# A change to a kernel

A Trainium2 kernel in raw Bass. Each change is traced through the code before it is run; then its result is given, and at the end why.

## The inputs

From the reference program:

~~~python
kernel_name = 'mk_flamingo_gated_d2_seqx_r8_d25e2c'
~~~

The reference program's inputs, by name, type and shape:

~~~text
x: float32 [8, 128, 256]
ctx_2048: float32 [8, 128, 256]
g_xattn: float32 [2]
g_ffn: float32 [2]
L0_xattn_ssm_kernel: float32 [16, 256]
L0_xattn_D: float32 [16]
L0_ffn_w_gate: float32 [256, 64]
L0_ffn_w_shared_up: float32 [256, 128]
L0_ffn_w_shared_down: float32 [64, 256]
L0_ffn_w_up: float32 [64, 256, 64]
L0_ffn_w_down: float32 [64, 32, 256]
L1_xattn_time_decay: float32 [256]
L1_xattn_time_first: float32 [256]
L1_ffn_gate_weight: float32 [8, 256]
L1_ffn_w_gate: float32 [8, 176, 256]
L1_ffn_w_up: float32 [8, 176, 256]
L1_ffn_w_down: float32 [8, 256, 176]
L1_ffn_w_shared_gate: float32 [352, 256]
L1_ffn_w_shared_up: float32 [352, 256]
L1_ffn_w_shared_down: float32 [256, 352]
~~~

## The kernel

This version passes the check below. Parts that the changes do not touch are left out, as marked.

~~~python
from contextlib import ExitStack
import concourse.bass as bass
from concourse import mybir
F32 = mybir.dt.float32
F32R = mybir.dt.float32r
BF16 = mybir.dt.bfloat16
U32 = mybir.dt.uint32
I32 = mybir.dt.int32
ALU = mybir.AluOpType
ACT = mybir.ActivationFunctionType
AX = mybir.AxisListType
P = 128
B, R, C = 8, 128, 256
NT = C // P
HEADS, HD = 16, 8
HG = 4
NHG = HEADS // HG
KW = HD * HD
BLK = NT * HG
LN_EPS = 1e-5
CF = 352
KT = (CF + P - 1) // P
CP = KT * P
E0, H0, TOP0, CAP0, HS0 = 64, 32, 6, 128, 64
ES0 = E0 + HS0 // H0
CH0 = ES0 * H0 // CF
CE0 = CF // H0
UW0 = CH0 * 2 * CF
NK0 = CH0 * KT
E1, H1, TOP1, HS1 = 8, 176, 2, 352
ES1 = E1 + HS1 // H1
CH1 = ES1 * H1 // CF
CE1 = CF // H1
# ... lines 34 to 47 stand in the diff
PIECES0 = (1, 2, 4, 5)
SPLITS0 = (0, 1, 3, 4)
RT0, RT1 = 11, 11
WK = 10
PK = 2
Y0 = 4
# ... lines 54 to 57 left out
def build(nc, small_d, x, ctx_t, ctx_rev, conv_pad, w0, w1, out):
    es = ExitStack()
    with es:
        def sb(name, shape, dt=F32, stack=es):
            return stack.enter_context(nc.sbuf_tensor(name, shape, dt))
        def pb(name, shape):
            return es.enter_context(nc.psum_tensor(name, shape, F32))
        def sem(name):
            return es.enter_context(nc.semaphore(name))
        small = sb("small", [P, SMALL])
        db = small[:, S_D:S_D + HEADS]
        gates_sb = small[:, S_GATE:S_GATE + 4]
        td = small[:, S_TD:S_TD + NT]
        fs = small[:, S_FS:S_FS + NT]
        wg0 = small[:, S_WG0:S_WG1].rearrange("p (t e) -> p t e", t=NT)
# ... lines 73 to 80 stand in the diff
        iota0 = sb("iota0", [P, E0])
        nhalf = sb("nhalf", [P, B])
        gt = sb("gt", [P, 4])
        tdc = sb("tdc", [P, NT])
# ... lines 85 to 94 left out
        xn = sb("xn", [P, C])
        a_stage = ExitStack()
        anti = sb("anti", [P, P], stack=a_stage)
        bstq = sb("bstq", [P, B, 6], stack=a_stage)
        mvq = sb("mvq", [P, B, 2], stack=a_stage)
        veq = sb("veq", [P, B], stack=a_stage)
        rsq = sb("rsq", [P, B], stack=a_stage)
        iota_i = sb("iota_i", [P, E0], I32, stack=a_stage)
        tz = sb("tz", [P, 2, HG, 2 * P], stack=a_stage)
        z = sb("z", [P, NT, HG, B * KW], stack=a_stage)
        qt = sb("qt", [P, NT, B, R], stack=a_stage)
        prod = sb("prod", [P, 4, B * KW], stack=a_stage)
# ... lines 107 to 115 stand in the diff
        av = sb("av", [P, CF])
        hw = sb("hw", [P, 2, CP])
        hT_hi = sb("hT_hi", [P, 2, CP], F32R)
        hT_lo = sb("hT_lo", [P, 2, CP], F32R)
# ... lines 120 to 123 left out
        xn2 = sb("xn2", [P, C])
        yt = xn2[:, :].rearrange("p (t r) -> p t r", t=NT)
        eq = sb("eq", [P, TOP0, E0])
        xT = sb("xT", [P, NT, R])
        xT_hi = sb("xT_hi", [P, 2, NT, R], F32R)
# ... lines 129 to 144 left out
        ve2 = sb("ve2", [P, 1])
        rs2 = sb("rs2", [P, 1])
        U = [pb(f"U{i}", [P, 2, 512]) for i in range(2)]
        HT = [pb(f"HT{i}", [P, 512]) for i in range(2)]
# ... lines 149 to 155 stand in the diff
        def up0(low, t, a, b):
            return (w0_hi, w0_lo)[low][:, t * UW0 + a:t * UW0 + b]
        def up1(low, t, a, b):
            return (w1u_hi, w1u_lo)[low][:, t * UW1 + a:t * UW1 + b]
        def down0(low, k):
            return (w0_hi, w0_lo)[low][:, NT * UW0 + k * C:NT * UW0 + (k + 1) * C]
        def down1_at(k):
            return (k // DPR) * UW0 + (k % DPR) * C
        def down1(low, k):
            return (w0_hi, w0_lo)[low][:, down1_at(k):down1_at(k) + C]
# ... lines 166 to 173 stand in the diff
        s0_hi, s0_lo = sem("s0_hi"), sem("s0_lo")
# ... lines 175 to 181 stand in the diff
        ln_step, var_ok, rstd_ok, xn_ok = sem("ln_step"), sem("var_ok"), sem("rstd_ok"), sem("xn_ok")
        xT_ps, xT_ok, xT_hi_ok, xT_lo_ok = sem("xT_ps"), sem("xT_ok"), sem("xT_hi_ok"), sem("xT_lo_ok")
        lg_ps, nmx_ok, exp_ok, route, mask_ok = sem("lg_ps"), sem("nmx_ok"), sem("exp_ok"), sem("route"), sem("mask_ok")
        pos_ps, g_ok, run_ok = sem("pos_ps"), sem("g_ok"), sem("run_ok")
        up_ps, sil_ok, av_ok, hw_ok = sem("up_ps"), sem("sil_ok"), sem("av_ok"), sem("hw_ok")
        hT_ps, hT_hi_ok, hT_lo_ok, down_ps = sem("hT_ps"), sem("hT_hi_ok"), sem("hT_lo_ok"), sem("down_ps")
        x2_ok, x4_ok, pad_ok, hpad_ok = sem("x2_ok"), sem("x4_ok"), sem("pad_ok"), sem("hpad_ok")
        ln2_step, var2_ok, rstd2_ok, xn2_ok = sem("ln2_step"), sem("var2_ok"), sem("rstd2_ok"), sem("xn2_ok")
# ... lines 190 to 195 stand in the diff
            return t[:, bass.ds(b, 1)].rearrange("p o c -> p (o c)")
        def ctx_of(b):
            if isinstance(b, int):
                return ct[:, :, b, :]
            return ct[:, :, bass.ds(b, 1), :].rearrange("p t o r -> p t (o r)")
        @block.sync
        def _(sp):
# ... lines 203 to 241 stand in the diff
            sp.wait_ge(out_done, 16 * B)
        @block.gpsimd
        def _(pool):
            pool.memset(ident[:], 0.0).then_inc(memset_ok, 1)
            pool.memset(anti[:], 0.0).then_inc(memset_ok, 1)
            pool.memset(tri[:], 1.0).then_inc(memset_ok, 1)
            pool.memset(ones[:], 1.0).then_inc(const_ok, 1)
            pool.memset(nhalf[:], -0.5).then_inc(const_ok, 1)
            pool.iota(iota_i[:], [[1, E0]], base=0, channel_multiplier=0).then_inc(iota_ok, 1)
            pool.wait_ge(memset_ok, 3)
            pool.affine_select(out=ident[:], in_=ident[:], compare_op=ALU.not_equal, fill=1.0, base=0,
                               pattern=[[-1, P]], channel_multiplier=1).then_inc(const_ok, 1)
            pool.affine_select(out=anti[:], in_=anti[:], compare_op=ALU.not_equal, fill=1.0, base=-(P - 1),
                               pattern=[[1, P]], channel_multiplier=1).then_inc(const_ok, 1)
# ... lines 256 to 285 stand in the diff
            def rstd2(b):
                pool.wait_ge(var2_ok, b + 1)
                pool.tensor_tensor(rs2[:], ve2[:], nhalf[:, 0:1], ALU.pow).then_inc(rstd2_ok, 1)
            def xT_low(n, par):
                pool.wait_ge(xT_hi_ok, n + 1)
                pool.tensor_tensor(xT_lo[:, par], xT[:], xT_hi[:, par].bitcast(F32), ALU.subtract)\
                    .then_inc(xT_lo_ok, 1)
            def weigh(q, par, weights, width):
                pool.wait_ge(av_ok, q + 1)
                if not (isinstance(q, int) and q < 2):
                    pool.wait_ge(hT_ps, q - 1)
                experts = CF // width
                pool.tensor_tensor(hw[:, par, 0:CF].rearrange("p (e h) -> p e h", e=experts),
                                   av[:].rearrange("p (e h) -> p e h", e=experts),
                                   weights.unsqueeze(2).to_broadcast([P, experts, width]), ALU.mult)\
                    .then_inc(hw_ok, 1)
            def weigh0(q, c, par):
# ... lines 303 to 312 stand in the diff
                pool.wait_ge(ek_ok, b + 1)
                pool.tensor_tensor(ev[:], ek[:], ctx_of(b), ALU.mult).then_inc(ev_ok, 1)
            def scaled_sum(b, s, count):
                pool.wait_ge(wk, WK * b + count)
                pool.tensor_tensor(s[:, :, 0:R], s[:, :, 0:R], c1[:].unsqueeze(2).to_broadcast([P, NT, R]),
                                   ALU.mult).then_inc(pk, 1)
            def divided(b):
                pool.wait_ge(kT_ps, b + 1)
                pool.sem_inc(passed_pool, 1)
                pool.tensor_copy(yt[:, :, 0:1], ctx_of(b)[:, :, 0:1]).then_inc(y_ok, 1)
                pool.wait_ge(wk, WK * b + WK)
                pool.tensor_tensor(yt[:, :, 1:R], ev[:, :, 1:R], ek[:, :, 1:R], ALU.mult).then_inc(y_ok, 1)
# ... lines 325 to 335 stand in the diff
                        if not first:
                            rstd2(b - 1)
                        rstd(b + 1)
# ... lines 339 to 342 left out
                    if k == CH0 - LAG:
# ... lines 344 to 346 left out
                    (weigh1 if last and c < LAG else weigh0)(q + k, c, tile_par)
                    if k == 2 and not first:
                        own_terms(b - 1)
# ... lines 350 to 367 stand in the diff
                    step0(2 * i + (k + 1), 1 - k, False, False)
            step0(B - 1, 1, False, True)
            def step1(b, par, first, last):
                q = CH1 * b + (Q1 + LAG)
                for k in range(CH1 if not last else CH1 - LAG):
# ... lines 373 to 382 left out
                    if k == CH1 - LAG:
                        pool.wait_ge(g_ok, b + (B + 2))
                    weigh1(q + k, (k + LAG) % CH1, par if k < CH1 - LAG else 1 - par)
                    if k == 1 and first:
                        own_terms(B - 1)
                    if first:
                        for m in DOWNS1[k]:
                            low_down1(m)
# ... lines 391 to 393 left out
            with pool.Fori(0, (B - 2) // 2) as i:
# ... lines 395 to 398 left out
        def _(act):
            act.wait_ge(small_in, 16)
            act.activation(gt[:], gates_sb, ACT.Tanh).then_inc(setup_act, 1)
# ... lines 402 to 405 left out
            act.activation(c1[:], umax[:], ACT.Exp, scale=-1.0).then_inc(setup_act, 1)
            act.activation(c2[:], umin[:], ACT.Exp).then_inc(setup_act, 1)
            for b in range(B):
# ... lines 409 to 424 stand in the diff
            def exp1(b):
                act.wait_ge(nmx_ok, b + 1)
                act.activation(es0[:, 0:E1], LG1, ACT.Exp, bias=nmx[:, 0:1]).then_inc(exp_ok, 1)
            def ek_of(b):
                act.wait_ge(kT_ps, b + 1)
                act.activation(ek[:].rearrange("p t r -> p (t r)"), TURN, ACT.Exp).then_inc(ek_ok, 1)
            def silu(q, par):
                act.wait_ge(up_ps, q + 1)
                if not (isinstance(q, int) and q == 0):
                    act.wait_ge(av_ok, q)
                act.activation(sil[:], U[par][:, 0, 0:CF], ACT.Silu).then_inc(sil_ok, 1)
            def high(q, par):
                act.wait_ge(hT_ps, q + 1)
# ... lines 438 to 464 stand in the diff
                        else:
                            exp0(b + 1)
                        if not first:
                            ek_of(b - 1)
            turned(0, 0)
            exp0(0)
# ... lines 471 to 478 stand in the diff
                    step0(2 * i + (k + 1), 1 - k, False, False)
            step0(B - 1, 1, False, True)
            def step1(b, par, first, last):
                q = CH1 * b + (Q1 + LAG)
                for k in range(CH1 if not last else CH1 - LAG):
                    upar = (CH1 * par + LAG + k) % 2
# ... lines 485 to 488 left out
                    if first:
                        for m in DOWNS1[k]:
                            split_down1(m)
# ... lines 492 to 500 left out
            with act.Fori(0, (B - 2) // 2) as i:
# ... lines 502 to 505 left out
        def _(pe):
            def turn(dst, src):
                return pe.transpose(dst, src, ident[:])
            pe.wait_ge(const_ok, 5)
            def q_turn(b):
                pe.wait_ge(qn_ok, b + 1)
                if b >= 4:
                    pe.wait_ge(qT_ok, b - 3)
# ... lines 514 to 549 stand in the diff
            def logits(n, w, dst):
                pe.wait_ge(xT_ok, n + 1)
                if not (isinstance(n, int) and n == 0):
                    pe.wait_ge(exp_ok, n)
                for t in range(NT):
                    mm = pe.matmul(dst, xT[:, t, :], w[:, t, :], start=(t == 0), stop=(t == NT - 1))
                mm.then_inc(lg_ps, 1)
            def places(b):
                pe.wait_ge(mask_ok, b + 1)
                pe.wait_ge(run_ok, b + 1)
                pe.matmul(PS, tri[:], maskb[:], start=True, stop=False)
                pe.matmul(PS, ones[:], run[:], start=False, stop=True).then_inc(pos_ps, 1)
# ... lines 562 to 572 stand in the diff
                                       start=(i == 0), stop=(i == len(parts) - 1))
                mm.then_inc(up_ps, 1)
            def turn_h(q, par):
                pe.wait_ge(hw_ok, q + 1)
                if not (isinstance(q, int) and q < 2):
                    pe.wait_ge(hT_lo_ok, q - 1)
                for k in range(KT):
# ... lines 580 to 597 stand in the diff
            def yT(b):
                pe.wait_ge(y_ok, 2 * b + 2)
                for t in range(NT):
                    mm = turn(TURN[:, t * P:(t + 1) * P], yt[:, t, :])
                mm.then_inc(yT_ps, 1)
            def step0(b, par, first, last):
                q = CH0 * b + LAG
                for k in range(CH0):
                    c = (k + LAG) % CH0
                    if k < CH0 - LAG:
                        up(q + k, b, par, c, c % 2, up0)
                    elif last:
                        if c == 0:
                            pe.wait_ge(s1_lo, NU1)
# ... lines 612 to 617 left out
                    down(q + (k - LAG), (c + 1) % 2, k, CH0, down0, (x2_ok, b) if k == 0 and not first else None)
# ... lines 619 to 622 left out
                    if k == CH0 - LAG and not last:
                        places(b + 1)
                if not first:
# ... lines 626 to 632 stand in the diff
                    places(0)
            turn_h(0, 0)
            step0(0, 0, True, False)
            with pe.Fori(0, (B - 2) // 2) as i:
# ... lines 637 to 639 left out
            def step1(b, par, first, last):
                q = CH1 * b + (Q1 + LAG)
                for k in range(CH1 if not last else CH1 - LAG):
                    c, own = (k + LAG) % CH1, k < CH1 - LAG
                    upar = (CH1 * par + LAG + k) % 2
                    up(q + k, b + (B if own else B + 1), par if own else 1 - par, c, upar, up1)
# ... lines 646 to 648 left out
                    if first:
                        pe.wait_ge(s1_lo, NU1 + KT * (k + 1))
                    down(q + (k - LAG), 1 - upar, k, CH1, down1,
# ... lines 652 to 660 left out
            with pe.Fori(0, (B - 2) // 2) as i:
# ... lines 662 to 664 left out
            for c in range(CH1 - LAG, CH1):
                q = Q_END - CH1 + c
                if c < CH1 - 1:
                    turn_h(q + 1, (q + 1) % 2)
                down(q, q % 2, c, CH1, down1)
        @block.vector
        def _(dve):
# ... lines 672 to 681 left out
            dve.sem_inc(prod_ok, Y0)
            def z_of(hg, h):
                rows = cr[:, 0, :, bass.ds(hg * (HG * HD) + h * HD, HD)]
                dve.tensor_tensor(z[:, 0, h, :].rearrange("p (b i j) -> p b i j", b=B, i=HD),
                                  rows.unsqueeze(3).to_broadcast([P, B, HD, HD]),
                                  rows.unsqueeze(2).to_broadcast([P, B, HD, HD]), ALU.mult).then_inc(z_dve, 1)
            def tap_0(hg, h):
                block0 = dyn(tz[:, :, h, 0:P], hg % 2 if isinstance(hg, int) else hg & 1)
                dve.scalar_tensor_tensor(out=block0, in0=anti[:], scalar=db[:, bass.ds(hg * HG + h, 1)],
                                         in1=block0, op0=ALU.mult, op1=ALU.add).then_inc(toep_ok, 1)
# ... lines 692 to 701 stand in the diff
            dve.wait_ge(qstep, B)
            for b in range(B):
# ... lines 704 to 709 stand in the diff
                                  ALU.subtract, ALU.mult).then_inc(qn_ok, 1)
            dve.wait_ge(qT_ok, B)
            def sum_rows(hg, k):
                h, t = k // NT, k % NT
                dve.wait_ge(prod_ok, BLK * hg + (k + 1 + Y0))
                dve.tensor_reduce(oc[:, t, :, bass.ds(hg * (HG * HD) + h * HD, HD)],
                                  prod[:, k % 4, :].rearrange("p (b i j) -> p b j i", b=B, i=HD),
                                  AX.X, ALU.add).then_inc(oc_ok, 1)
            def step(hg, last):
                for k in range(BLK):
                    h, t = k // NT, k % NT
                    dve.wait_ge(conv_ps, BLK * hg + (k + 1))
                    if k >= 4:
                        dve.wait_ge(oc_ok, BLK * hg + (k - 3))
                    q = qt[:, t, :, bass.ds(hg * (HG * HD) + h * HD, HD)]
                    dve.tensor_tensor(prod[:, k % 4, :].rearrange("p (b i j) -> p b i j", b=B, i=HD),
                                      Y[k % Y0].rearrange("p (b i j) -> p b i j", b=B, i=HD),
                                      q.unsqueeze(3).to_broadcast([P, B, HD, HD]), ALU.mult)\
                        .then_inc(prod_ok, 1)
# ... lines 729 to 735 stand in the diff
                sum_rows(hg, BLK - 1)
                dve.wait_ge(oc_ok, BLK * (hg + 1))
            with dve.Fori(0, NHG - 1) as hg:
                step(hg, False)
            step(NHG - 1, True)
            def tile_of(b):
                return dyn(xs, b)
# ... lines 743 to 748 left out
            def normed(n, b):
                if not (isinstance(n, int) and n == 0):
                    dve.wait_ge(xT_ps, n)
                dve.wait_ge(rstd_ok, n + 1)
                dve.tensor_scalar(xn[:], tile_of(b), mv[:, 0:1], rs[:, 0:1], ALU.subtract, ALU.mult)\
# ... lines 754 to 760 stand in the diff
            stats(0, 0, x1_ok, 1)
            add_conv(1)
            add_conv(2)
# ... lines 764 to 770 left out
            dve.memset(hw[:, :, CF:CP], 0.0).then_inc(pad_ok, 1)
            dve.wait_ge(pad_ok, 4)
            def best(top, experts, at):
                after(dve.max(v8[:], sc[:, 0:experts]), route, at + 1)
                after(dve.max_index(i8[:], v8[:], sc[:, 0:experts]), route, at + 2)
                after(dve.tensor_copy(f8[:], i8[:]), route, at + 3)
                dve.tensor_tensor(eq[:, 0:top, 0:experts],
                                  iota0[:, 0:experts].unsqueeze(1).to_broadcast([P, top, experts]),
                                  f8[:, 0:top].unsqueeze(2).to_broadcast([P, top, experts]),
                                  ALU.is_equal).then_inc(route, 1)
            def chosen(top, experts, at):
                dve.wait_ge(route, at + 4)
                after(dve.tensor_reduce(mask[:, 0:experts], eq[:, 0:top, 0:experts].rearrange("p k e -> p e k"),
                                        AX.X, ALU.add), route, at + 5)
            def route0(b):
                at = RT0 * b
                dve.wait_ge(exp_ok, b + 1)
                after(dve.tensor_scalar(sc[:], es0[:], 1.0, None, ALU.add), route, at + 1)
                after(dve.reciprocal(sc[:], sc[:]), route, at + 2)
                best(TOP0, E0, at + 2)
# ... lines 791 to 793 left out
            def scores0(b):
                at = RT0 * b + 7
                dve.tensor_tensor(msc[:], mask[:], sc[:], ALU.mult).then_inc(route, 1)
                dve.tensor_reduce(den[:], v8[:, 0:TOP0], AX.X, ALU.add).then_inc(route, 1)
                dve.wait_ge(route, at + 2)
                dve.reciprocal(rden[:], den[:]).then_inc(route, 1)
            def weights0(b, par):
                at = RT0 * b + 10
                dve.wait_ge(pos_ps, b + 1)
                if not (isinstance(b, int) and b == 0):
                    dve.wait_ge(hw_ok, CH0 * b - CH0 + 1)
                dve.wait_ge(route, at)
                after(dve.scalar_tensor_tensor(out=g[:, par, 0:E0], in0=PS, scalar=float(CAP0), in1=msc[:],
                                               op0=ALU.is_lt, op1=ALU.mult), route, at + 1)
                dve.tensor_scalar(g[:, par, 0:E0], g[:, par, 0:E0], rden[:, 0:1], None, ALU.mult).then_inc(g_ok, 1)
# ... lines 809 to 812 left out
            def route1(b):
                at = RT1 * b + RT0 * B
                dve.wait_ge(exp_ok, b + (B + 1))
                after(dve.tensor_reduce(den[:], es0[:, 0:E1], AX.X, ALU.add), route, at + 1)
                after(dve.reciprocal(rden[:], den[:]), route, at + 2)
                after(dve.tensor_scalar(sc[:, 0:E1], es0[:, 0:E1], rden[:, 0:1], None, ALU.mult), route, at + 3)
                best(TOP1, E1, at + 3)
            def weights1(b, par):
                at = RT1 * b + RT0 * B
                chosen(TOP1, E1, at + 3)
                dve.tensor_tensor(msc[:, 0:E1], mask[:, 0:E1], sc[:, 0:E1], ALU.mult).then_inc(route, 1)
                dve.tensor_reduce(den[:], v8[:, 0:TOP1], AX.X, ALU.add).then_inc(route, 1)
                dve.wait_ge(route, at + 10)
                after(dve.reciprocal(rden[:], den[:]), route, at + 11)
                dve.tensor_scalar(g1[:, par, 0:E1], msc[:, 0:E1], rden[:, 0:1], None, ALU.mult).then_inc(g_ok, 1)
            def act_of(q, par):
                dve.wait_ge(sil_ok, q + 1)
                if not (isinstance(q, int) and q == 0):
                    dve.wait_ge(hw_ok, q)
                dve.tensor_tensor(av[:], sil[:], U[par][:, 1, 0:CF], ALU.mult).then_inc(av_ok, 1)
            def low(q, par):
                dve.wait_ge(hT_hi_ok, q + 1)
                dve.tensor_tensor(hT_lo[:, par], HT[par][:, 0:CP], hT_hi[:, par].bitcast(F32), ALU.subtract)\
                    .then_inc(hT_lo_ok, 1)
            def add(q, b, gate, done):
                dve.wait_ge(down_ps, q)
                dve.scalar_tensor_tensor(out=tile_of(b), in0=DN[:, 0:C], scalar=gt[:, gate:gate + 1],
                                         in1=tile_of(b), op0=ALU.mult, op1=ALU.add).then_inc(done, 1)
# ... lines 841 to 847 left out
            def normed2(b):
                dve.wait_ge(rstd2_ok, b + 1)
                dve.tensor_scalar(xn2[:], tile_of(b), mv2[:, 0:1], rs2[:, 0:1], ALU.subtract, ALU.mult)\
                    .then_inc(xn2_ok, 1)
            def scan(b, dst, src, ready):
                dve.wait_ge(*ready)
                for t in range(NT):
                    dve.tensor_tensor_scan(dst[:, t, 1:R + 1], dc[:, t:t + 1].to_broadcast([P, R]),
                                           src[:, t, :], 0.0, ALU.mult, ALU.add).then_inc(wk, 1)
            def with_own(b, own, s, count):
                dve.wait_ge(pk, PK * b + count)
                for t in range(NT):
                    dve.scalar_tensor_tensor(out=own[:, t, :], in0=own[:, t, :], scalar=c2[:, t:t + 1],
                                             in1=s[:, t, 0:R], op0=ALU.mult, op1=ALU.add).then_inc(wk, 1)
# ... lines 862 to 864 left out
            def add_y(b):
                dve.wait_ge(yT_ps, b + 1)
                dve.scalar_tensor_tensor(out=tile_of(b), in0=TURN, scalar=gt[:, 1:2],
                                         in1=tile_of(b), op0=ALU.mult, op1=ALU.add).then_inc(x3_ok, 1)
            def step0(b, par, first, last):
                q = CH0 * b + LAG
                def act(k):
                    act_of(q + k, (k + LAG) % 2)
                def low_of(k):
                    low(q + (k - 2), (k + LAG) % 2)
# ... lines 875 to 879 left out
                else:
                    stats(b + 1, b + 1, x1_ok, B)
# ... lines 882 to 929 left out
            low(0, 0)
            step0(0, 0, True, False)
            with dve.Fori(0, (B - 2) // 2) as i:
# ... lines 933 to 935 left out
            def step1(b, par, first, last):
                q = CH1 * b + (Q1 + LAG)
                last_b = B - 1
                def act(k):
                    act_of(q + k, (CH1 * par + LAG + k) % 2)
                def low_of(k):
                    low(q + (k - 2), (CH1 * par + LAG + k) % 2)
# ... lines 943 to 982 left out
            with dve.Fori(0, (B - 2) // 2) as i:
# ... lines 984 to 986 left out
_SHAPE = (B, R, C)
def kernel(x, ctx_2048, g_xattn, g_ffn, L0_xattn_ssm_kernel, L0_xattn_D, L0_ffn_w_gate, L0_ffn_w_shared_up,
# ... lines 989 to 997 left out
    def rows_first(a):
        return a.reshape(-1, P, C).transpose(1, 0, 2).reshape(P, -1)
    x = np.asarray(x)
    ctx = np.asarray(ctx_2048).transpose(2, 0, 1).reshape(NT, P, B, R)
    ctx_t = ctx.transpose(1, 0, 2, 3)
# ... lines 1003 to 1005 left out
    def gate_value(gate, value, chunks):
        both = np.stack([gate.reshape(C, chunks, CF), value.reshape(C, chunks, CF)], axis=2)
        return channels_first(both.reshape(C, -1))
    def padded_rows(w, chunks):
        w = np.concatenate([w.reshape(chunks, CF, C), np.zeros((chunks, CP - CF, C), f32)], axis=1)
        return rows_first(w)
    up0, sh0 = np.asarray(L0_ffn_w_up), np.asarray(L0_ffn_w_shared_up)
    w0 = np.concatenate([
        gate_value(np.concatenate([up0[:, :, :H0].transpose(1, 0, 2).reshape(C, -1), sh0[:, HS0:]], axis=1),
                   np.concatenate([up0[:, :, H0:].transpose(1, 0, 2).reshape(C, -1), sh0[:, :HS0]], axis=1), CH0),
        padded_rows(np.concatenate([np.asarray(L0_ffn_w_down).reshape(-1, C), np.asarray(L0_ffn_w_shared_down)]), CH0),
    ], axis=1)
    gate1 = np.concatenate([np.asarray(L1_ffn_w_gate).reshape(-1, C), np.asarray(L1_ffn_w_shared_gate)]).T
    value1 = np.concatenate([np.asarray(L1_ffn_w_up).reshape(-1, C), np.asarray(L1_ffn_w_shared_up)]).T
    down1 = np.concatenate([np.asarray(L1_ffn_w_down).transpose(0, 2, 1).reshape(-1, C),
                            np.asarray(L1_ffn_w_shared_down).T])
    w1 = np.concatenate([gate_value(gate1, value1, CH1), padded_rows(down1, CH1)], axis=1)
# ... lines 1023 to 1029 left out
    arrays = {"small": small, "x": x, "ctx_t": ctx_t, "ctx_rev": ctx_rev, "conv_pad": conv_pad, "w0": w0, "w1": w1}
# ... lines 1031 to 1037 left out
~~~

## The check

Each version is built for the chip and then run in the instruction-level simulator with its race detector on. The run must end, and the outputs must be finite and agree with the reference within bounds. A version can fail by a data race, a semaphore race, a deadlock, NaN or inf, wrong values, a read of memory that it has not written, or a refusal by the build. The simulator fills memory that was never written with NaN and refuses most reads of bytes that still belong to an earlier tile.

## Change 1, to the kernel above

~~~diff
--- before.py
+++ after.py
@@ -34,14 +34,20 @@
 UW1 = CH1 * 2 * CF
 NK1 = CH1 * KT
 Q1 = CH0 * B
-SL = 4
-PC0 = (NT * UW0 + NK0 * C) // (NHG * SL)
-PCU1 = NT * UW1 // (SL * B)
-NU1 = SL * B
-PCD1 = C
+L0 = 4
+W0 = NT * UW0 + NK0 * C
+NP0 = 16
+PC0 = W0 // NP0
+NPZ, NPL = 2, 3
+GR1 = 4
+NU1 = GR1 * B
+PCU1 = NT * UW1 // NU1
 ND1 = NK1
-DPR = (UW0 // 2) // C
+DPR = 3 * KT
+D1_OVER = -(-DPR * C // (2 * CF))
 DP0 = ND1 - 2 * KT
+DOWNS0 = [list(range(a, b)) for a, b in ((0, 0), (0, 0), (0, 2), (2, 4), (4, 6), (6, DP0))]
+Z0_POOL = (1, 2, 3)
 LAG = 3
 Q_END = Q1 + CH1 * B
 DOWNS1 = [list(range(DP0 + a, DP0 + b)) for a, b in ((0, 2), (2, 2), (2, 4), (4, ND1 - DP0), (0, 0))]
@@ -73,8 +79,10 @@
         wg1 = small[:, S_WG1:SMALL].rearrange("p (t e) -> p t e", t=NT)
         xs = sb("xs", [P, B, C])
         w0_hi = sb("w0_hi", [P, NT * UW0 + NK0 * C], F32R)
-        w0_lo = sb("w0_lo", [P, NT * UW0 + NK0 * C], F32R)
-        stage1 = sb("stage1", [P, SL, PCD1])
+        w0_in_place = ExitStack()
+        w0_raw = sb("w0_raw", [P, W0], stack=w0_in_place)
+        w0_in_place.close()
+        w0_lo = sb("w0_lo", [P, W0], F32R)
         ident = sb("ident", [P, P])
         tri = sb("tri", [P, P], BF16)
         ones = sb("ones", [P, P], BF16)
@@ -107,9 +115,11 @@
         oc = sb("oc", [P, NT, B, R], stack=a_stage)
         cr = sb("cr", [P, NT, B, R], stack=a_stage)
         qn = oc[:].rearrange("p t b r -> p (t b r)").rearrange("p (b c) -> p b c", b=B)
-        stage0 = sb("stage0", [P, SL, PC0], stack=a_stage)
         a_stage.close()
         w1u_hi = sb("w1u_hi", [P, NT * UW1], F32R)
+        w1_in_place = ExitStack()
+        w1_raw = sb("w1_raw", [P, NT * UW1], stack=w1_in_place)
+        w1_in_place.close()
         w1u_lo = sb("w1u_lo", [P, NT * UW1], F32R)
         ct = sb("ct", [P, NT, B, R])
         sil = sb("sil", [P, CF])
@@ -149,7 +159,7 @@
         DN = pb("DN", [P, 512])
         M0 = pb("M0", [P, 512])
         Y = [U[0][:, 0, :], U[0][:, 1, :], U[1][:, 0, :], U[1][:, 1, :]]
-        M = [M0, HT[0], HT[1], DN]
+        M = [M0, HT[0], HT[1], DN] + Y
         TURN, LG, PS = M0[:, 0:C], M0[:, C:C + E0], M0[:, C + E0:C + 2 * E0]
         g1 = g[:, :, E0 - E1:E0 - E1 + ES1]
         LG1 = M0[:, C:C + E1]
@@ -166,8 +176,9 @@
         ctx_in = [sem(f"ctx_in{i}") for i in range(NT)]
         x_in, small_in, ct_in, out_done = sem("x_in"), sem("small_in"), sem("ct_in"), sem("out_done")
         toep0_in, toep_in = sem("toep0_in"), sem("toep_in")
-        stage0_in = [sem(f"stage0_in{i}") for i in range(SL)]
-        stage1_in = [sem(f"stage1_in{i}") for i in range(SL)]
+        w0_in = [sem(f"w0_in{i}") for i in range(L0)]
+        w1_in = [sem(f"w1_in{i}") for i in range(L0)]
+        down1_in = [sem(f"down1_in{j}") for j in range(CH1)]
         memset_ok, const_ok, iota_ok = sem("memset_ok"), sem("const_ok"), sem("iota_ok")
         passed_dve, passed_pool = sem("passed_dve"), sem("passed_pool")
         setup_dve, setup_act = sem("setup_dve"), sem("setup_act")
@@ -175,7 +186,7 @@
         s1_hi, s1_lo = sem("s1_hi"), sem("s1_lo")
         qstep, qvar_ok, qrstd_ok, qn_ok = sem("qstep"), sem("qvar_ok"), sem("qrstd_ok"), sem("qn_ok")
         qT_ps, qT_ok = sem("qT_ps"), sem("qT_ok")
-        toep_ok, z_dve, z_pool = sem("toep_ok"), sem("z_dve"), sem("z_pool")
+        toep_ok, z_dve, z_pool, z0_pool = sem("toep_ok"), sem("z_dve"), sem("z_pool"), sem("z0_pool")
         conv_ps, oc_ok = sem("conv_ps"), sem("oc_ok")
         prod_ok = sem("prod_ok")
         oT_ps, x1_ok = sem("oT_ps"), sem("x1_ok")
@@ -190,6 +201,9 @@
         kT_ps, ek_ok, ev_ok, wk, pk = sem("kT_ps"), sem("ek_ok"), sem("ev_ok"), sem("wk"), sem("pk")
         y_ok, yT_ps, x3_ok = sem("y_ok"), sem("yT_ps"), sem("x3_ok")
         block = es.enter_context(nc.Block())
+        def z_dve_count(hg, h):
+            own = [i for i in range(HG) if i not in Z0_POOL]
+            return HG + len(own) * (hg - 1) + own.index(h) + 1 if hg else h + 1
         def dyn(t, b):
             if isinstance(b, int):
                 return t[:, b]
@@ -203,39 +217,30 @@
             def toeplitz(hg, signal):
                 src = bass.AP(conv_pad.tensor, hg * (HG * 3 * P), [[1, P], [3 * P, HG], [1, 2 * P]])
                 sp.dma_start(tz[:, hg % 2], src).then_inc(signal, 16)
-            def pieces0(grp):
-                for k in range(SL):
-                    if grp > 0:
-                        sp.wait_ge(s0_lo, SL * (grp - 1) + k + 1)
-                    at = (grp * SL + k) * PC0
-                    sp.dma_start(stage0[:, k, :], w0[:, at:at + PC0]).then_inc(stage0_in[k], 16)
             sp.dma_start(small[:], small_d).then_inc(small_in, 16)
             sp.dma_start(cr[:, 0], ctx_rev[:, 0]).then_inc(ctx_in[0], 16)
+            sp.dma_start(xs[:], x.rearrange("b r c -> r b c")).then_inc(x_in, 16)
             toeplitz(0, toep0_in)
             sp.dma_start(cr[:, 1], ctx_rev[:, 1]).then_inc(ctx_in[1], 16)
-            sp.dma_start(xs[:], x.rearrange("b r c -> r b c")).then_inc(x_in, 16)
             toeplitz(1, toep_in)
-            pieces0(0)
+            for i in range(L0):
+                part = slice(i * W0 // L0, (i + 1) * W0 // L0)
+                sp.dma_start(w0_raw[:, part], w0[:, part]).then_inc(w0_in[i], 16)
             for hg in range(2, NHG):
-                pieces0(hg - 1)
                 sp.wait_ge(toep_in, 16 * (hg - 1))
                 sp.wait_ge(conv_ps, BLK * (hg - 1))
                 toeplitz(hg, toep_in)
-            pieces0(NHG - 1)
             sp.wait_ge(x1_ok, B)
-            sp.wait_ge(s0_lo, NHG * SL)
-            def piece1(k, at, width):
-                sp.dma_start(stage1[:, k, 0:width], w1[:, bass.ds(at, width)]).then_inc(stage1_in[k], 16)
-            for k in range(SL):
-                piece1(k, k * PCU1, PCU1)
-            sp.dma_start(ct[:], ctx_t).then_inc(ct_in, 16)
-            with sp.Fori(1, B) as i:
-                for k in range(SL):
-                    sp.wait_ge(s1_lo, SL * i + (k + 1 - SL))
-                    piece1(k, (SL * i + k) * PCU1, PCU1)
-            for m in range(ND1):
-                sp.wait_ge(s1_lo, NU1 + m + 1 - SL)
-                piece1(m % SL, NT * UW1 + m * PCD1, PCD1)
+            for i in range(L0):
+                part = slice(i * NT * UW1 // L0, (i + 1) * NT * UW1 // L0)
+                sp.dma_start(w1_raw[:, part], w1[:, part]).then_inc(w1_in[i], 16)
+                if i == 0:
+                    sp.dma_start(ct[:], ctx_t).then_inc(ct_in, 16)
+            sp.wait_ge(up_ps, CH0 * (B - 1) + D1_OVER)
+            for j in range(CH1):
+                at, n = down1_at(KT * j), KT * C
+                sp.dma_start(w0_raw[:, at:at + n], w1[:, NT * UW1 + j * n:NT * UW1 + (j + 1) * n])\
+                    .then_inc(down1_in[j], 16)
             with sp.Fori(0, B) as b:
                 sp.wait_ge(x4_ok, b + 1)
                 sp.dma_start(out[bass.ds(b, 1)].rearrange("b r c -> r (b c)"), dyn(xs, b)).then_inc(out_done, 16)
@@ -256,30 +261,32 @@
             pool.affine_select(out=tri[:], in_=tri[:], compare_op=ALU.is_gt, fill=0.0, base=0,
                                pattern=[[1, P]], channel_multiplier=-1).then_inc(const_ok, 1)
             pool.wait_ge(const_ok, 5)
-            def z_of(hg, h):
-                rows = cr[:, 1, :, bass.ds(hg * (HG * HD) + h * HD, HD)]
-                pool.tensor_tensor(z[:, 1, h, :].rearrange("p (b i j) -> p b i j", b=B, i=HD),
+            def z_of(t, hg, h, signal):
+                rows = cr[:, t, :, bass.ds(hg * (HG * HD) + h * HD, HD)]
+                pool.tensor_tensor(z[:, t, h, :].rearrange("p (b i j) -> p b i j", b=B, i=HD),
                                    rows.unsqueeze(3).to_broadcast([P, B, HD, HD]),
-                                   rows.unsqueeze(2).to_broadcast([P, B, HD, HD]), ALU.mult).then_inc(z_pool, 1)
-            def low0(m, k):
+                                   rows.unsqueeze(2).to_broadcast([P, B, HD, HD]), ALU.mult).then_inc(signal, 1)
+            def low0(m):
                 pool.wait_ge(s0_hi, m + 1)
                 at = bass.ds(m * PC0, PC0)
-                pool.tensor_tensor(w0_lo[:, at], stage0[:, k, :], w0_hi[:, at].bitcast(F32),
+                pool.tensor_tensor(w0_lo[:, at], w0_raw[:, at], w0_hi[:, at].bitcast(F32),
                                    ALU.subtract).then_inc(s0_lo, 1)
-            pool.wait_ge(ctx_in[1], 16)
-            z_of(0, 0)
-            z_of(0, 1)
             pool.wait_ge(qvar_ok, 1)
             pool.tensor_tensor(rsq[:], veq[:], nhalf[:], ALU.pow).then_inc(qrstd_ok, 1)
-            z_of(0, 2)
-            z_of(0, 3)
+            pool.wait_ge(ctx_in[1], 16)
+            pool.wait_ge(ctx_in[0], 16)
+            for h in range(HG):
+                z_of(1, 0, h, z_pool)
             with pool.Fori(0, NHG - 1) as hg:
                 for h in range(HG):
-                    low0(SL * hg + h, h)
                     pool.wait_ge(conv_ps, BLK * hg + NT * (h + 1))
-                    z_of(hg + 1, h)
-            for k in range(SL):
-                low0(SL * (NHG - 1) + k, k)
+                    z_of(1, hg + 1, h, z_pool)
+                    if h in Z0_POOL:
+                        z_of(0, hg + 1, h, z0_pool)
+                    if h < NPZ:
+                        low0(NPZ * hg + h)
+            for m in range(NPZ * (NHG - 1), NP0):
+                low0(m)
             def rstd(n):
                 pool.wait_ge(var_ok, n + 1)
                 pool.tensor_tensor(rs[:], ve[:], nhalf[:, 0:1], ALU.pow).then_inc(rstd_ok, 1)
@@ -303,10 +310,10 @@
                 weigh(q, c % 2, g[:, par, c * CE0:(c + 1) * CE0], H0)
             def weigh1(q, c, par):
                 weigh(q, (CH1 * par + c) % 2, g1[:, par, c * CE1:(c + 1) * CE1], H1)
-            def low_up1(m, k):
+            def low_up1(m):
                 pool.wait_ge(s1_hi, m + 1)
                 at = bass.ds(m * PCU1, PCU1)
-                pool.tensor_tensor(w1u_lo[:, at], stage1[:, k, 0:PCU1], w1u_hi[:, at].bitcast(F32),
+                pool.tensor_tensor(w1u_lo[:, at], w1_raw[:, at], w1u_hi[:, at].bitcast(F32),
                                    ALU.subtract).then_inc(s1_lo, 1)
             def own_terms(b):
                 pool.wait_ge(ct_in, 16)
@@ -325,11 +332,10 @@
             def low_down1(k):
                 pool.wait_ge(s1_hi, NU1 + k + 1)
                 at = down1_at(k)
-                pool.tensor_tensor(w0_lo[:, at:at + C], stage1[:, k % SL, :], w0_hi[:, at:at + C].bitcast(F32),
+                pool.tensor_tensor(w0_lo[:, at:at + C], w0_raw[:, at:at + C], w0_hi[:, at:at + C].bitcast(F32),
                                    ALU.subtract).then_inc(s1_lo, 1)
             def step0(b, par, first, last):
                 q = CH0 * b + LAG
-                downs = iter(range(DP0))
                 for k in range(CH0):
                     c, tile_par = (k + LAG) % CH0, par if k < CH0 - LAG else 1 - par
                     if k == 0:
@@ -350,18 +356,17 @@
                     if k == 3 and not first:
                         scaled_sum(b - 1, sa, 4)
                     if last:
-                        for m in range(2 if k < 3 else 1):
-                            low_down1(next(downs))
+                        for m in DOWNS0[k]:
+                            low_down1(m)
                     elif k in PIECES0:
-                        j = PIECES0.index(k)
-                        low_up1(SL * b + (SL + j), j)
+                        low_up1(GR1 * b + (GR1 + PIECES0.index(k)))
             rstd(0)
             xT_low(0, 0)
             pool.wait_ge(g_ok, 1)
             for c in range(LAG):
                 weigh0(c, c, 0)
-            for j in range(SL):
-                low_up1(j, j)
+            for m in range(GR1):
+                low_up1(m)
             step0(0, 0, True, False)
             with pool.Fori(0, (B - 2) // 2) as i:
                 for k in range(2):
@@ -409,16 +414,15 @@
                 act.wait_ge(qT_ps, b + 1)
                 act.activation(qt[:, :, b, :], M[b % 4][:, 0:C].rearrange("p (t r) -> p t r", t=NT),
                                ACT.Copy).then_inc(qT_ok, 1)
-            with act.Fori(0, NHG) as grp:
-                for k in range(SL):
-                    act.wait_ge(stage0_in[k], 16 * (grp + 1))
-                    act.activation(w0_hi[:, bass.ds((grp * SL + k) * PC0, PC0)], stage0[:, k, :],
-                                   ACT.Copy).then_inc(s0_hi, 1)
+            for i in range(L0):
+                act.wait_ge(w0_in[i], 16)
+                for m in range(i * NP0 // L0, (i + 1) * NP0 // L0):
+                    at = slice(m * PC0, (m + 1) * PC0)
+                    act.activation(w0_hi[:, at], w0_raw[:, at], ACT.Copy).then_inc(s0_hi, 1)
             def turned(n, par):
                 act.wait_ge(xT_ps, n + 1)
                 act.activation(xT[:].rearrange("p t r -> p (t r)"), TURN, ACT.Copy).then_inc(xT_ok, 1)
-                act.wait_ge(xT_ok, n + 1)
-                act.activation(xT_hi[:, par], xT[:], ACT.Copy).then_inc(xT_hi_ok, 1)
+                act.activation(xT_hi[:, par].rearrange("p t r -> p (t r)"), TURN, ACT.Copy).then_inc(xT_hi_ok, 1)
             def exp0(b):
                 act.wait_ge(lg_ps, b + 1)
                 act.activation(es0[:], LG, ACT.Exp, scale=-1.0).then_inc(exp_ok, 1)
@@ -438,27 +442,26 @@
                 if not (isinstance(q, int) and q < 2):
                     act.wait_ge(down_ps, q - 1)
                 act.activation(hT_hi[:, par], HT[par][:, 0:CP], ACT.Copy).then_inc(hT_hi_ok, 1)
-            def split_up1(group, j):
-                act.wait_ge(stage1_in[j], 16 * (group + 1))
-                act.activation(w1u_hi[:, bass.ds((SL * group + j) * PCU1, PCU1)], stage1[:, j, 0:PCU1], ACT.Copy)\
-                    .then_inc(s1_hi, 1)
+            def split_up1(m):
+                at = bass.ds(m * PCU1, PCU1)
+                act.activation(w1u_hi[:, at], w1_raw[:, at], ACT.Copy).then_inc(s1_hi, 1)
             def split_down1(k):
-                act.wait_ge(stage1_in[k % SL], 16 * (B + k // SL + 1))
-                act.activation(w0_hi[:, down1_at(k):down1_at(k) + C], stage1[:, k % SL, :], ACT.Copy)\
-                    .then_inc(s1_hi, 1)
+                if k % KT == 0:
+                    act.wait_ge(down1_in[k // KT], 16)
+                at = down1_at(k)
+                act.activation(w0_hi[:, at:at + C], w0_raw[:, at:at + C], ACT.Copy).then_inc(s1_hi, 1)
             def step0(b, par, first, last):
                 q = CH0 * b + LAG
-                downs = iter(range(DP0))
                 for k in range(CH0):
                     silu(q + k, (k + LAG) % 2)
                     high(q + (k - 2), (k + LAG) % 2)
                     if k == 1:
                         turned(b + 1, 1 - par)
                     if last:
-                        for m in range(2 if k < 3 else 1):
-                            split_down1(next(downs))
+                        for m in DOWNS0[k]:
+                            split_down1(m)
                     elif k in SPLITS0:
-                        split_up1(b + 1, SPLITS0.index(k))
+                        split_up1(GR1 * b + (GR1 + SPLITS0.index(k)))
                     if k == 1:
                         if last:
                             exp1(0)
@@ -471,8 +474,10 @@
             for c in range(LAG):
                 silu(c, c % 2)
             high(0, 0)
-            for j in range(SL):
-                split_up1(0, j)
+            for i in range(L0):
+                act.wait_ge(w1_in[i], 16)
+            for m in range(GR1):
+                split_up1(m)
             step0(0, 0, True, False)
             with act.Fori(0, (B - 2) // 2) as i:
                 for k in range(2):
@@ -514,36 +519,39 @@
                 for t in range(NT):
                     mm = turn(M[b % 4][:, t * P:(t + 1) * P], qn[:, b, t * P:(t + 1) * P])
                 mm.then_inc(qT_ps, 1)
+            def conv(hg, h, t):
+                k = NT * h + t
+                tap, bank = tz[:, hg % 2, h], Y[k % Y0]
+                if t == 0:
+                    pe.wait_ge(toep_ok, HG * hg + h + 1)
+                    if hg > 0 and h in Z0_POOL:
+                        pe.wait_ge(z0_pool, len(Z0_POOL) * (hg - 1) + Z0_POOL.index(h) + 1)
+                    else:
+                        pe.wait_ge(z_dve, z_dve_count(hg, h))
+                else:
+                    pe.wait_ge(z_pool, HG * hg + h + 1)
+                pe.wait_ge(prod_ok, BLK * hg + k + 1)
+                if t == 0:
+                    mm = pe.matmul(bank, tap[:, 0:P], z[:, 0, h, :], start=True, stop=True)
+                else:
+                    pe.matmul(bank, tap[:, P:2 * P], z[:, 0, h, :], start=True, stop=False)
+                    mm = pe.matmul(bank, tap[:, 0:P], z[:, 1, h, :], start=False, stop=True)
+                mm.then_inc(conv_ps, 1)
+            conv(0, 0, 0)
             for b in range(B):
                 q_turn(b)
-            with pe.Fori(0, NHG // 2) as i:
-                for par in range(2):
-                    hg = 2 * i + par
-                    for h in range(HG):
-                        k = NT * h
-                        pe.wait_ge(toep_ok, HG * hg + h + 1)
-                        pe.wait_ge(z_dve, HG * hg + h + 1)
-                        pe.wait_ge(prod_ok, BLK * hg + k + 1)
-                        pe.matmul(Y[k % Y0], tz[:, par, h, 0:P], z[:, 0, h, :], start=True, stop=True)\
-                            .then_inc(conv_ps, 1)
-                        pe.wait_ge(z_pool, HG * hg + h + 1)
-                        pe.wait_ge(prod_ok, BLK * hg + k + 2)
-                        pe.matmul(Y[(k + 1) % Y0], tz[:, par, h, P:2 * P], z[:, 0, h, :], start=True, stop=False)
-                        pe.matmul(Y[(k + 1) % Y0], tz[:, par, h, 0:P], z[:, 1, h, :], start=False, stop=True)\
-                            .then_inc(conv_ps, 1)
+            conv(0, 0, 1)
+            for hg in range(NHG):
+                for h in range(1 if hg == 0 else 0, HG):
+                    for t in range(NT):
+                        conv(hg, h, t)
             pe.wait_ge(oc_ok, BLK * NHG)
-            def o_turn(b):
-                if b >= 4:
-                    pe.wait_ge(x1_ok, b - 3)
+            for b in range(B):
                 for t in range(NT):
-                    mm = turn(M[b % 4][:, t * P:(t + 1) * P], oc[:, t, b, :])
+                    mm = turn(M[b][:, t * P:(t + 1) * P], oc[:, t, b, :])
                 mm.then_inc(oT_ps, 1)
-            for b in range(B):
-                o_turn(b)
             def pre(n):
                 pe.wait_ge(xn_ok, n + 1)
-                if isinstance(n, int) and n == 0:
-                    pe.wait_ge(x1_ok, B)
                 for t in range(NT):
                     mm = turn(TURN[:, t * P:(t + 1) * P], xn[:, t * P:(t + 1) * P])
                 mm.then_inc(xT_ps, 1)
@@ -562,11 +570,14 @@
             def up(q, n, xpar, c, upar, w):
                 if not (isinstance(q, int) and q < 2):
                     pe.wait_ge(av_ok, q - 1)
+                if isinstance(q, int) and q < 2:
+                    pe.wait_ge(x1_ok, B - 2 + 2 * q)
                 if c == 0:
                     pe.wait_ge(xT_hi_ok, n + 1)
-                    pe.wait_ge(xT_lo_ok, n + 1)
                 parts = [(xT_hi, t, low) for t in range(NT) for low in (0, 1)] + [(xT_lo, t, 0) for t in range(NT)]
                 for i, (xp, t, low) in enumerate(parts):
+                    if c == 0 and i == 2 * NT:
+                        pe.wait_ge(xT_lo_ok, n + 1)
                     for half in range(2):
                         a = (2 * c + half) * CF
                         mm = pe.matmul(U[upar][:, half, 0:CF], xp[:, xpar, t, :], w(low, t, a, a + CF),
@@ -580,18 +591,19 @@
                     mm = turn(HT[par][:, k * P:(k + 1) * P], hw[:, par, k * P:(k + 1) * P])
                 mm.then_inc(hT_ps, 1)
             def down(q, par, c, chunks, w, free=None):
-                pe.wait_ge(hT_lo_ok, q + 1)
+                pe.wait_ge(hT_hi_ok, q + 1)
                 if free:
                     pe.wait_ge(*free)
-                for k in range(KT):
-                    for i, (h, low) in enumerate(((hT_hi, 0), (hT_hi, 1), (hT_lo, 0))):
-                        mm = pe.matmul(DN[:, 0:C], h[:, par, k * P:(k + 1) * P], w(low, c * KT + k),
-                                       start=(c == 0 and k == 0 and i == 0),
-                                       stop=(c == chunks - 1 and k == KT - 1 and i == 2))
+                parts = [(hT_hi, k, low) for k in range(KT) for low in (0, 1)] + [(hT_lo, k, 0) for k in range(KT)]
+                for i, (h, k, low) in enumerate(parts):
+                    if i == 2 * KT:
+                        pe.wait_ge(hT_lo_ok, q + 1)
+                    mm = pe.matmul(DN[:, 0:C], h[:, par, k * P:(k + 1) * P], w(low, c * KT + k),
+                                   start=(c == 0 and i == 0), stop=(c == chunks - 1 and i == len(parts) - 1))
                 mm.then_inc(down_ps, 1)
             def kT(b):
                 pe.wait_ge(xn2_ok, b + 1)
-                pe.wait_ge(xT_ok, b + 3)
+                pe.wait_ge(xT_hi_ok, b + 3)
                 for t in range(NT):
                     mm = turn(TURN[:, t * P:(t + 1) * P], xn2[:, t * P:(t + 1) * P])
                 mm.then_inc(kT_ps, 1)
@@ -626,7 +638,7 @@
                     yT(b - 1)
             pre(0)
             logits(0, wg0, LG)
-            pe.wait_ge(s0_lo, NHG * SL)
+            pe.wait_ge(s0_lo, NP0)
             for c in range(LAG):
                 up(c, 0, 0, c, c % 2, up0)
                 if c == 0:
@@ -692,10 +704,6 @@
             dve.wait_ge(ctx_in[0], 16)
             for h in range(HG):
                 z_of(0, h)
-            dve.wait_ge(const_ok, 5)
-            dve.wait_ge(toep0_in, 16)
-            for h in range(HG):
-                tap_0(0, h)
             dve.wait_ge(x_in, 16)
             for b in range(B):
                 dve.bn_stats(bstq[:, b, :], xs[:, b, :]).then_inc(qstep, 1)
@@ -704,6 +712,10 @@
                 dve.bn_aggr(mvq[:, b, :], bstq[:, b, :]).then_inc(qstep, 1)
             dve.wait_ge(qstep, 2 * B)
             dve.tensor_scalar(veq[:], mvq[:, :, 1], LN_EPS, None, ALU.add).then_inc(qvar_ok, 1)
+            dve.wait_ge(const_ok, 5)
+            dve.wait_ge(toep0_in, 16)
+            for h in range(HG):
+                tap_0(0, h)
             dve.wait_ge(qrstd_ok, 1)
             for b in range(B):
                 dve.tensor_scalar(qn[:, b, :], xs[:, b, :], mvq[:, b, 0:1], rsq[:, b:b + 1],
@@ -729,7 +741,8 @@
                     if k == 0 and not last:
                         dve.wait_ge(toep_in, 16 * (hg + 1))
                     if t == NT - 1 and not last:
-                        z_of(hg + 1, h)
+                        if h not in Z0_POOL:
+                            z_of(hg + 1, h)
                         tap_0(hg + 1, h)
                     if k > 0:
                         sum_rows(hg, k - 1)
@@ -754,7 +767,7 @@
                     .then_inc(xn_ok, 1)
             def add_conv(b):
                 dve.wait_ge(oT_ps, b + 1)
-                dve.scalar_tensor_tensor(out=xs[:, b, :], in0=M[b % 4][:, 0:C], scalar=gt[:, 0:1],
+                dve.scalar_tensor_tensor(out=xs[:, b, :], in0=M[b][:, 0:C], scalar=gt[:, 0:1],
                                          in1=xs[:, b, :], op0=ALU.mult, op1=ALU.add).then_inc(x1_ok, 1)
             dve.wait_ge(setup_act, 5)
             add_conv(0)
~~~

### Trace

1. Hunks in order.
 - Constants: L0, W0, NP0, PC0, GR1, NU1, PCU1, DPR, D1_OVER, DOWNS0, Z0_POOL.
 - SBUF: `w0_raw` on the bytes of `w0_lo`, `w1_raw` on those of `w1u_lo`; both stages removed.
 - PSUM: `M` gains the four Y banks.
 - Semaphores: `w0_in`, `w1_in`, `down1_in`, `z0_pool` are new.
 - SP: DMA order, fewer waits, down1 loads gated by `up_ps`.
 - Pool: `z_of` takes t, `low0` reads `w0_raw`, `low_up1`/`low_down1` re-indexed.
 - ACT: w0 split, `turned` reads TURN twice, w1 splits re-indexed.
 - PE: `conv` helper, transposes into eight banks, `pre` loses its x1 wait, `up` and `down` defer the low waits, `kT` waits on `xT_hi_ok`.
 - DVE: `tap_0(0, h)` later, `z_of` skipped for three heads, `add_conv` reads `M[b]`.

2. Sizes. CH0 = 66·32/352 = 6, UW0 = 4224, KT = 3, NK0 = 18. W0 = 8448 + 4608 = 13056, PC0 = 816, and each quarter of 3264 is four pieces. CH1 = 5, UW1 = 3520, NT·UW1 = 7040, NU1 = 32, PCU1 = 220; a quarter of 1760 is eight pieces. SBUF shrinks by stage1 (4 KiB) and stage0, so no space question arises.

3. Does the `w0_raw`/`w0_lo` overlay lose data? ACT reads piece m of `w0_raw` and increments `s0_hi`; Pool does `pool.wait_ge(s0_hi, m + 1)` and subtracts in place at identical offsets. The pool loop runs m = 0,1 / 2,3 / 4,5, then 6 to 15: 16 increments. PE waits `s0_lo, NP0`. Every byte is written by the DMA before its read. Closed.

4. Does the `w1_raw` DMA land on live a_stage bytes? The a_stage offsets are tz 1088, z 9280, qt 25664, prod 33856, oc 42048, cr 50240 to 58432. `w1u_hi` takes 0 to 28160 and `w1_raw` 28160 to 56320, hence qt, prod, oc and cr. SP waits `x1_ok, B`; each `add_conv` waits `oT_ps`, whose transposes follow `oc_ok, BLK * NHG`, thus every product and conv. Pool's reads of cr signal `z_pool` or `z0_pool`, which PE awaited. The removed `s0_lo` wait guarded only stage0. Closed.

5. Down1 loads. DPR = 9; `D1_OVER` = −((−2304)//704) = 4. Bytes overwritten are elements 0..2304 (t = 0, chunks 0 to 3) and 4224..5760 (t = 1, chunks 0 to 2). SP waits `up_ps` ≥ 42 + 4 = 46, so the last batch's chunk 3 is finished. That increment comes from the up at k = 0 of the last step0 (q = 45), and the first `split_down1` sits at k = 2, so no cycle forms. Groups of three stay within one row of nine. DOWNS0 covers 0..8, DP0 = 9.

6. w1 up pieces: 0 to 3 first, then 4b + 4 + j for b = 0..6, ending at 31. Pool and ACT use the same order; 32 counts reach `s1_lo`. Good.

7. Conv semaphores. `own` = [0], so `z_dve_count(hg, 0)` = 4 + hg for hg > 0; DVE gives 4, then one per group. `z0_pool` wants 3(hg−1) + index + 1; Pool gives three per group in order 1, 2, 3. Pool's rewrite of z head h waits `conv_ps` BLK·hg + 2(h+1), after both convs of that head. With the seed of 4, `prod_ok` ≥ 8hg + k + 1 means the product four back is done, so the Y bank is free. `conv(0,0,0)` before the q turns needs only `tap_0` and `z_dve`, which DVE does before `qrstd_ok`. No hang.

8. Eight transpose banks. Y banks 4 to 7 are free after all `oc_ok`. `up` for q = 0 waits `x1_ok` 6 (M[4], M[5] are U[0]); q = 1 waits 8 (U[1]). M0 before `pre(0)`: `stats(0, 0, x1_ok, 1)` comes after `add_conv(0)`, and `xn_ok` follows it. Closed without the removed wait.

9. Deferred waits. In `up`, index 4 is the first `xT_lo` part and waits there. In `down`, index 6 is the first `hT_lo` part, likewise. Start and stop each occur once per group. `down` and `low` touch different banks, DN and HT.

10. `turned`. Before, one ACT read of TURN raised `xT_ok`, then ACT read xT from SBUF. Now:
 `act.activation(xT[:]..., TURN, ACT.Copy).then_inc(xT_ok, 1)`
 `act.activation(xT_hi[:, par]..., TURN, ACT.Copy).then_inc(xT_hi_ok, 1)`
 Who may write M0 while the second runs? `kT` was moved to `xT_hi_ok`. `logits` was not: it still has `pe.wait_ge(xT_ok, n + 1)` and its dst is `LG`, `M0[:, C:C + E0]`, in the same 2 KiB bank as `TURN = M0[:, 0:C]`.

11. Run n = 0 with the visible lines: `pre(0)` then `logits(0, wg0, LG)`, and only then `up`, the first PE wait on `xT_hi_ok`. xT_ok reaches 1 when the first copy completes; ACT goes straight on to the second copy of 256 columns of M0, and PE starts four-partition-quadrant writes into columns 256..319 of M0. Could an address difference save it? The Trainium skill's PSUM page states that TensorE writing and ScalarE reading one bank × quadrant at once raises a collision even at disjoint columns, with bad reads. All 128 partitions are involved on both sides. The ScalarE page's rates put an ACTIVATE of that width at a few hundred ns, so overlap is expected on this first trip. Nothing on PE or ACT orders the pair.

12. Second point in the same place: Pool's `xT_low` reads `xT` after only `xT_hi_ok`; the ACT wait on `xT_ok` that tied the two is gone. The Trainium skill calls the ACT queue strict FIFO, which makes this less pressing than step 11.

13. Later trips: for n ≥ 2 the placing of `kT` against `logits` is in left-out lines; a `kT` in front would order them, but n = 0 has no `kT` before it.

14. Weighing: overlays, counts and bank reuse close. The open fault is the M0 pair of step 11, met at the first tile and unordered on every schedule. Expected result: a PSUM bank conflict between ACT's read of TURN and PE's write of LG, unless the detector judges by bytes alone.

Verdict before the run: it fails with a data race (chance of passing: 32 in 100).

### Result

The version failed with a data race.

~~~text
PsumBankConflict: PSUM bank conflict (core 0): PE WRITE(M0) and the earlier Activation READ(M0) both use PSUM bank 7, partitions 0-31, and nothing orders them: the earlier instruction is Activation instruction #31 and engine PE is only synchronized with Activation instructions through #30.
Prior Instruction I-801 : ACT Activation out=[dt.float32r@xT_hi_set:[[512, 128], [1, 256]]] in=[dt.float32@M0_set:[[512, 128], [1, 256]], 0, 1, 0] func=ActivationFunctionType.Copy  update:S[xT_hi_ok]++1
Current Instruction I-1530 :  PE Matmult wait:S[xT_ok]>=1 out=[dt.float32@M0_set+256:[[512, 128], [1, 64]]] in=[dt.float32@small_set+24:[[168, 128], [1, 64]], dt.float32@xT_set:[[256, 128], [1, 128]]] start_tensor_calc=True stop_tensor_calc=False tile_size=(128, 128) tile_position=(0, 0) 
~~~

## Trying a fix

Step 11 found this fault: PE I-1530 is the matmul of `logits` into `LG`, waiting only for `S[xT_ok]>=1`; Activation #31, I-801, is the second copy of `TURN`, signalling `xT_hi_ok`. PE is covered through #30. The wait must cover #31, as the one in `kT` already does.

~~~diff
--- before.py
+++ after.py
@@ -557,5 +557,5 @@
                 mm.then_inc(xT_ps, 1)
             def logits(n, w, dst):
-                pe.wait_ge(xT_ok, n + 1)
+                pe.wait_ge(xT_hi_ok, n + 1)
                 if not (isinstance(n, int) and n == 0):
                     pe.wait_ge(exp_ok, n)
~~~

`xT_hi_ok` comes from the later of two activations in ACT's strict FIFO, so its count n + 1 covers the write of `xT` and both reads of M0. `turned(n)` does not depend on `logits(n)`, so no cycle forms. Pool's `xT_low` relies on the same order. What remains is a fault that the early stop hid, perhaps in the overlaid weights or the down1 loads; the recounted waits there hold, so a pass is likely. Chance of passing: 85 in 100.

The patched version passed the check.

The pass confirms that `logits` behind `xT_hi_ok` cures the fault; the patched version was not run on a chip. It gives up the overlap of `logits` with the second copy of `TURN`, which the bank forbids anyway. `xT_ok` now has no waiter in the printed lines, so `logits` and `xT_low` both read `xT` on the order of the two ACT copies. No hunk of the change was tested alone.

## Why change 1 failed

The deciding rule, in the message and the Trainium skill's PSUM page, is that accesses by two engines to one bank and quadrant must be ordered even at disjoint columns. Before the change the second copy read `xT` from SBUF, so `xT_ok` marked the only read of M0 in `turned`. By that page a chip is harmed when the two overlap: an error status and, in most cases, wrong data in the colliding read.

The trace in hindsight. Steps 10 and 11 decided it and hold. Step 2 counts `stage0` as SBUF saved, but `stage0` lay in `a_stage`, whose bytes the tensors from `w1u_hi` on reuse and run past, so only `stage1` lowers the peak; that no space question arises still holds. The message settles the doubt that ended step 14: the checker judges by bank and not by bytes alone. Step 13 rested on left-out lines about later tiles, and the reported case does not need them. Step 12's second point, Pool reading `xT` after only `xT_hi_ok`, is still in the patched version, where `logits` now reads `xT` behind the same semaphore. The simulator accepted that, as `xT_hi_ok` comes from a later ACT instruction than the write of `xT`.

To carry over. When a second read of a PSUM tile is added behind a new semaphore, check every access by another engine to that bank in the same quadrants, a read as well as a write, whatever its columns: here `kT` was moved to the new semaphore and `logits`, writing other columns of M0, was not.
